# A change to a kernel

A Trainium2 kernel in raw Bass for eight cores. Each change is traced through the code before it is run; then its result is given, and at the end why.

## The inputs

From the reference program:

~~~python
kernel_name = 'mk_decoder_preln_d2_seqx_r4_160f4c'
~~~

The reference program's inputs, by name, type and shape, before any split over the cores:

~~~text
x: float32 [8, 256, 256]
ctx_768: float32 [8, 256, 192]
mask_BxS2_bk0: bool [8, 256]
L0_attn_in_proj_w: float32 [1024, 256]
L0_attn_conv_w: float32 [512, 4]
L0_attn_conv_b: float32 [512]
L0_attn_x_proj_w: float32 [96, 512]
L0_attn_dt_proj_w: float32 [512, 64]
L0_attn_dt_proj_b: float32 [512]
L0_attn_A_log: float32 [512, 16]
L0_attn_D: float32 [512]
L0_attn_conv_w_b: float32 [512, 4]
L0_attn_conv_b_b: float32 [512]
L0_attn_x_proj_w_b: float32 [96, 512]
L0_attn_dt_proj_w_b: float32 [512, 64]
L0_attn_dt_proj_b_b: float32 [512]
L0_attn_A_b_log: float32 [512, 16]
L0_attn_D_b: float32 [512]
L0_attn_out_proj_w: float32 [256, 512]
L0_xattn_ln1_g: float32 [256]
L0_xattn_ln1_b: float32 [256]
L0_xattn_ln2_g: float32 [192]
L0_xattn_ln2_b: float32 [192]
L0_xattn_Wq: float32 [256, 256]
L0_xattn_bq: float32 [256]
L0_xattn_Wk: float32 [192, 256]
L0_xattn_bk: float32 [256]
L0_xattn_Wv: float32 [192, 256]
L0_xattn_bv: float32 [256]
L0_xattn_Wo: float32 [256, 256]
L0_xattn_bo: float32 [256]
L0_ffn_weight: float32 [256, 256]
L1_attn_W_DQ: float32 [256, 32]
L1_attn_b_DQ: float32 [32]
L1_attn_W_UQ: float32 [32, 1024]
L1_attn_b_UQ: float32 [1024]
L1_attn_W_DKV: float32 [256, 32]
L1_attn_b_DKV: float32 [32]
L1_attn_W_UK: float32 [32, 1024]
L1_attn_b_UK: float32 [1024]
L1_attn_W_UV: float32 [32, 1024]
L1_attn_b_UV: float32 [1024]
L1_attn_W_QR: float32 [32, 256]
L1_attn_b_QR: float32 [256]
L1_attn_W_KR: float32 [256, 32]
L1_attn_b_KR: float32 [32]
L1_attn_W_O: float32 [1024, 256]
L1_attn_b_O: float32 [256]
L1_xattn_ln_x_g: float32 [192]
L1_xattn_ln_x_b: float32 [192]
L1_xattn_ln_l_g: float32 [256]
L1_xattn_ln_l_b: float32 [256]
L1_xattn_qn_g: float32 [64]
L1_xattn_kn_g: float32 [64]
L1_xattn_Wq: float32 [256, 256]
L1_xattn_Wkv: float32 [512, 192]
L1_xattn_Wlkv: float32 [512, 256]
L1_xattn_Wo: float32 [256, 256]
L1_xattn_bo: float32 [256]
L1_ffn_U1: float32 [256, 64]
L1_ffn_V1: float32 [64, 1024]
L1_ffn_b1: float32 [1024]
L1_ffn_U2: float32 [1024, 64]
L1_ffn_V2: float32 [64, 256]
L1_ffn_b2: float32 [256]
~~~

## The kernel

This version passes the check below. Parts that the changes do not touch are left out, as marked.

~~~python
from contextlib import ExitStack
import concourse.bass as bass
from concourse import mybir
F32 = mybir.dt.float32
U8 = mybir.dt.uint8
BF16 = mybir.dt.bfloat16
ALU = mybir.AluOpType
ACT = mybir.ActivationFunctionType
AX_X = mybir.AxisListType.X
P = 128
NCORES = 8
SEQ, DM = 256, 256
T = SEQ // P
EPS = 1e-5
BANK = 512
DIN, NSTATE, TAPS, RANK = 512, 16, 4, 64
CH = DIN // P
W = CH * SEQ
PAD = TAPS - 1
# ... lines 20 to 35 left out
NH, DK, LAT, ROPE = 8, 128, 32, 32
KEYW = LAT + ROPE + 1
QROW = 64
DH = 64
H1 = DM // DH
FF, LR = 1024, 64
MASKED = -1e30
PAIRS = NH // 2
QUADS = PAIRS + H1
COLS = {}
# ... lines 46 to 50 left out
ROWS = {"bo0": 0, "bo": DM, "bo1": 2 * DM, "b2": 3 * DM}
NROWS = 4 * DM
# ... lines 53 to 56 left out
CONTEXT = (("lcols", (P, NLCOLS)), ("ctx", (P, T, DC)), ("wk0", (P, 2, E0)), ("wv0", (P, 2, E0)), ("wq0", (P, 2, E0)),
           ("wq0t", (P, 2, DM)), ("wo0", (P, 2, DM)), ("wkv1", (P, 2, 2 * DM)), ("out_w", (P, CH, DM)))
LAYERS = (("wf", (P, 2, DM)), ("w_dq", (P, 2, LAT)), ("w_kv", (P, 2, LAT + ROPE)),
          ("uq_t", (DK, NH, LAT + 1)), ("uk_t", (DK, NH, LAT + 1)), ("uv_t", (DK, NH, LAT)), ("w_o", (DK, NH, DM)),
          ("fold_q", (P, NH, P)), ("wq1", (P, 2, DM)), ("wlkv1", (P, 2, 2 * DM)), ("wo1", (P, 2, DM)),
          ("u1", (P, 2, 2 * LR)), ("v1w", (P, FF // 2)), ("u2", (P, FF // P, LR)), ("v2w", (P, DM)))
# ... lines 63 to 86 left out
def carve(region, shapes):
    views, at = {}, 0
    for name, shape in shapes:
        n = columns(shape)
        view = region[0:shape[0], at:at + n]
# ... lines 92 to 96 left out
        at += n
# ... lines 98 to 100 left out
SEMAPHORES = """x_in head_in in_x_in in_z_in proj_in_0 proj_in_1 context_in layers_in rows_in mask_in
# ... lines 102 to 112 left out
    w_lat lat_mm cq_saved kk_saved ckvn_mm ckvn_saved head_mm head_saved scored maxed max_scaled pexp rinv p_normed p_normed_pool p_turned
    pt_act pt_dve pv_mm o_act o_dve out1_mm
    k1l_mm q1_mm v1l_mm v1l_act v1l_dve k_sq q_sq qss_mm k_ss ms rms k1l_normed k1l_turned q1_saved k1l_act k1l_dve
    gamma_ready p5_mm p5_saved h_mm gelu qt_mm qt_saved y_mm""".split()
def decoder_kernel(nc, dram):
    with ExitStack() as stack:
# ... lines 119 to 128 left out
        wq1, wlkv1, wo1, u1, v1w, u2, v2w = (w[n] for n in "wq1 wlkv1 wo1 u1 v1w u2 v2w".split())
        rows = sb("rows", [P, NROWS])
        mask_u8 = sb("mask_u8", [1, SEQ], U8)
        x_sb = sb("x_sb", [P, T, DM])
# ... lines 133 to 141 left out
        m_norm = sb("m_norm", [P, T, DM])
        norm_t = sb("norm_t", [P, 2, SEQ])
        xc_region = sb("xc_region", [P, 2 * W])
        xc = [xc_region[:, d * W:(d + 1) * W].rearrange("p (c l) -> p c l", c=CH) for d in range(2)]
# ... lines 146 to 149 left out
        soft_region = sb("soft_region", [P, 5 * W])
        delta_region = sb("delta_region", [P, 4 * W])
        delta, du = ([delta_region[:, (2 * i + d) * W:(2 * i + d + 1) * W] for d in range(2)] for i in range(2))
        inject = sb("inject", [P, INJ, W])
        state_region = sb("state", [P, (HBUF - 1) * W])
        state = [state_region[:, k * W:(k + 1) * W] for k in range(HBUF - 1)] + [soft_region[:, 2 * W:3 * W]]
        decay = [b_region[:, 3 * W:4 * W], *(soft_region[:, k * W:(k + 1) * W] for k in (0, 1, 4))]
        ro_region = sb("ro_region", [P, RO * W])
        readout = ro_region[:, :].rearrange("p (k n) -> p k n", k=RO)
        gate = sb("gate", [P, W])
# ... lines 160 to 171 left out
        after_diag = carve(xc_region, (("gq_t", (P, 2, SEQ)), ("vo", (P, T, DM))))
        after_inproj = carve(region["inproj"], (("k1_t", (P, 2, 2 * SEQ)),))
        du_t = [region["inproj"][:, d * W:(d + 1) * W].rearrange("p (t e) -> p t e", t=T) for d in range(2)]
        after_xproj = carve(region["proj"], (("fold_v", (P, 2, DM)), ("q1_sq", (P, 2, SEQ)), ("mask", (P, SEQ))))
# ... lines 176 to 181 left out
        k1c = sb("k1c", [P, T, DM])
# ... lines 183 to 191 left out
        after_soft = {**carve(soft_region, (("buv_rep", (P, NH, P)), ("k_sq", (P, T * DM)))),
                      **carve(soft_region[:, 3 * W:], (("tern", (P, 3, 2 * DM)), ("k_n", (P, T, DM))))}
        tern, buv_rep, k_sq, k_n = (after_soft[n] for n in "tern buv_rep k_sq k_n".split())
        after_scan = {**carve(delta_region, (("pe", (P, 2, 1024)), ("p_t", (P, 2, 1024)))),
                      **carve(b_region, (("h", (P, FF // P, SEQ)), ("qh", (P, NH, SEQ)))),
                      **carve(b_region[:, FF // P * SEQ:], (("pe_late", (P, 2, 1024)),))}
        after_sums = carve(ro_region, (("nrm", (P, T, DM)), ("x_t", (P, 2, SEQ)), ("cq", (P, SEQ)), ("kk", (P, SEQ)), ("o_t", (P, 2, SEQ)),
                                       ("q1_t", (P, 2, SEQ)), ("p5_t", (P, SEQ)), ("qt5", (P, SEQ))))
        nrm, x_t, cq, kk, o_t, q1_t, p5_t, qt5 = (after_sums[n] for n in "nrm x_t cq kk o_t q1_t p5_t qt5".split())
        pe_, p_t, h_sb, qh, pe_late = (after_scan[n] for n in "pe p_t h qh pe_late".split())
        gamma = sb("gamma", [P, 1])
        negm = sb("negm", [P, H1, 4])
        rsum = sb("rsum", [P, T, NH])
        rinv = sb("rinv_sb", [P, T, NH])
        heads_01 = sb("heads_01", [P, 2])
        ckvn = sb("ckvn", [P, T, LAT])
        v1 = sb("v1", [P, 4, DM])
        k_ss = sb("k_ss_sb", [P, 4 * T])
        ms = sb("ms_sb", [P, 2, 4 * T])
        rms = sb("rms_sb", [P, 2, 4 * T])
        q_rms = rms[:, 1, :].rearrange("p (t h) -> p t h", t=T)
        ps = stack.enter_context(nc.psum_tensor("ps", [P, 8 * BANK], F32))
        BK = [ps[:, BANK * i:BANK * (i + 1)] for i in range(8)]
        D = [ps[:, 2 * BANK * i:2 * BANK * (i + 1)] for i in range(4)]
        Y, INJECT = D[0], [D[1], D[2]]
        DT = [D[0], D[2]]
        CB, SPARE = BK[6], BK[7]
# ... lines 219 to 230 stand in the diff
        c_in = [[s[f"c_{way}_{g}"] for g in range(len(C_GROUPS))] for way in ("first", "second")]
        def col(name, c=0, n=P):
            at = COLS[name][0] + c
            return lcols[0:n, at:at + 1]
        def row(name, n=DM):
            return rows[:, ROWS[name]:ROWS[name] + n]
        def half(ap, h):
            return ap[:, h * BANK:(h + 1) * BANK]
        sc_attn0 = float(E0) ** -0.5
        sc_mla = 1.0 / float(DK + ROPE) ** 0.5
        sc_attn1 = float(DH) ** -0.5
        SPARE_JOBS = (("du_0", (4,)), ("du_1", (6,)), ("qb", (8,)), ("c_turn", (10,)), ("k0", (12, 12, 13, 14)),
                      ("v0", (16, 16, 17, 18)), ("gq", (20, 20, 21, 22)), ("kb", (24, 24)), ("vo", (26, 26, 27, 28)))
        JOBS = [*(name for name, _ in SPARE_JOBS), "ternary"]
        FILLED = {step: (name, steps) for name, steps in SPARE_JOBS for step in steps}
        EMPTIED = {min(steps[-1] + DBUF, STEPS - 1): name for name, steps in SPARE_JOBS}
        def job(name):
            return JOBS.index(name)
        block = stack.enter_context(nc.Block())
        @block.sync
        def _(sp):
# ... lines 252 to 255 left out
            for d in range(2):
                for lo, n in ((d * XP, XP), (2 * XP + d * DIN, DIN)):
                    sp.dma_start(region["proj"][:, lo:lo + n], dram["proj"][:, lo:lo + n]).then_inc(s[f"proj_in_{d}"], 16)
            sp.dma_start(region["inproj"][:, IN_X:2 * IN_X], dram["inproj"][:, IN_X:2 * IN_X]).then_inc(s["in_z_in"], 16)
            for d in range(2):
# ... lines 261 to 263 left out
                for g, (lo, hi) in enumerate(C_GROUPS):
                    src = c_dram[d:d + 1, lo:hi, :].partition_broadcast(P).rearrange("p a n l -> p (a n) l")
                    if d:
                        sp.wait_ge(s["read_pool"], hi)
                    sp.dma_start(c_rows[:, lo:hi, :], src).then_inc(c_in[d][g], 16)
# ... lines 269 to 278 left out
        def _(pool):
# ... lines 280 to 291 left out
            def soft_times_x(h):
                pool.wait_ge(s["delta_ready"], 2 + h + 1)
                pool.tensor_tensor(half(du[1], h), half(delta[1], h), half(xc_region[:, W:2 * W], h), ALU.mult).then_inc(s["du_ready"], 1)
# ... lines 295 to 311 left out
            def read_out(step):
                d, n = step // NSTATE, state_of(step)
                for g, (lo, hi) in enumerate(C_GROUPS):
                    if n == lo:
# ... lines 316 to 349 left out
            def add_bias(n, name):
                pool.wait_ge(s["normed"], T * n + T)
                pool.tensor_tensor(x_sb[:, :, :], x_sb[:, :, :], row(name).unsqueeze(1).broadcast_to([P, T, DM]), ALU.add).then_inc(s["x_biased"], 1)
# ... lines 353 to 368 left out
            for head in range(H1 - 1):
# ... lines 370 to 377 left out
        def _(act):
# ... lines 379 to 382 left out
            act.activation(norm_t[:, 0, :], BK[6][:, 0:SEQ], ACT.Copy).then_inc(s["norm_t_saved"], 1)
            act.preload_act_table(ACT.Silu)
            act.wait_ge(s["pads"], 2 * CH + 1)
            def conv_first(d, c):
                at = PAD * 2 if d else 0
                act.activation(xc[d][:, c, :], xpad[c][:, at:at + SEQ], ACT.Identity, bias=cols[:, d, C_CONVB + c:C_CONVB + c + 1],
# ... lines 389 to 402 left out
            act.activation(xdbl[0:XD, 0, :], BK[6][0:XD, 0:SEQ], ACT.Copy).then_inc(s["xdbl_saved"], 1)
# ... lines 404 to 410 left out
            def copy(dst, src, **more):
                return act.activation(dst, src, ACT.Identity if more else ACT.Copy, **more)
            def copy_scaled(dst, src, scale):
                return act.activation(dst, src, ACT.Copy, scale=scale)
            def spare(name):
# ... lines 416 to 428 left out
                elif name == "gq":
                    act.wait_ge(s["gq_scaled"], 1)
                    for c in range(2):
                        last = act.activation(gq_t[:, c, :], SPARE[:, c * SEQ:(c + 1) * SEQ], ACT.Copy, scale=g_sc[:, c:c + 1])
# ... lines 433 to 435 left out
                elif name == "kb":
                    last = act.activation(kb_row[:, :], SPARE[0:1, 0:SEQ], ACT.Copy, scale=sc_attn0)
# ... lines 438 to 455 left out
            for step in range(STEPS):
# ... lines 457 to 459 left out
                lo, hi = (1, SEQ) if d == 0 else (0, SEQ - 1)
# ... lines 461 to 470 left out
                for c in range(CH):
                    at = c * NSTATE + state_of(step)
                    if n == 0 and c % 2 == 0:
                        act.wait_ge(s["delta_ready"], 2 * d + c // 2 + 1)
                    last = act.activation(chunks(decay[step % DBUF])[:, c, lo:hi], chunks(delta[d])[:, c, lo:hi], ACT.Exp,
                                          scale=a_neg[:, d, at:at + 1])
# ... lines 477 to 489 left out
            copy(gated[:, 0, :, :].rearrange("p c k -> p (c k)"), half(D[2], 0)).then_inc(s["gated_act"], 1)
            act.wait_ge(s["k1c_mm"], 1)
            copy(k1c[:, :, :].rearrange("p t d -> p (t d)"), SPARE)
            act.activation(c_sq[:, :], SPARE, ACT.Square).then_inc(s["k1c_saved"], 1)
            def turned(n, g=None, b=None):
                act.wait_ge(s["turned"], T * n + 1)
                if g is None:
                    act.activation(x_t[:, :, 0:P], BK[4][:, 0:2 * P].rearrange("p (c k) -> p c k", c=2), ACT.Copy).then_inc(s["turned_act"], 1)
                else:
                    act.activation(x_t[:, 0, 0:P], BK[4][:, 0:P], ACT.Identity, scale=col(g), bias=col(b))
                    act.activation(x_t[:, 1, 0:P], BK[4][:, P:2 * P], ACT.Identity, scale=col(g, 1), bias=col(b, 1)).then_inc(s["turned_act"], 1)
            def exps(quad, sp, n, keys):
                if quad >= PAIRS:
                    act.wait_ge(s["max_scaled"], quad - PAIRS + 1)
                if 2 <= quad < PAIRS + 2:
                    act.wait_ge(s["p_turned"], quad - 1)
                for r in range(n):
                    if quad < PAIRS:
                        act.wait_ge(s["maxed"], T * quad + r // 2 + 1)
                    c, h = (r // 2, 2 * quad + r % 2) if quad < PAIRS else (r, quad - PAIRS)
# ... lines 510 to 518 stand in the diff
                act.activation(pe_[:, 0, c * SEQ:(c + 1) * SEQ], BK[c][:, 0:SEQ], ACT.Exp,
                               bias=negm[:, 0, c:c + 1], accum_out=rsum[:, c, 0:1]).then_inc(s["exp0"], 1)
            act.wait_ge(s["p0_turned"], 1)
            act.activation(p_t[:, 0, 0:SEQ], BK[6][:, 0:SEQ], ACT.Copy).then_inc(s["p0_act"], 1)
            act.wait_ge(s["k1c_mm"], 2)
            copy(v1[:, 0:2, :].rearrange("p t d -> p (t d)"), BK[4]).then_inc(s["v1c_saved"], 1)
            turned(1)
            act.wait_ge(s["k1c_turned"], 1)
            copy(k1_t[:, :, 0:SEQ], SPARE.rearrange("p (c k) -> p c k", c=2)).then_inc(s["k1c_t_saved"], 1)
            act.wait_ge(s["fold_mm"], 2)
            prod = BK[2][QROW:QROW + LAT + 1, 0:NH * (LAT + 1)].rearrange("p (h n) -> p h n", h=NH)
            act.activation(fold_v[:, :, :].rearrange("p c n -> p (c n)"), BK[6], ACT.Copy).then_inc(s["fold_saved"], 1)
            turned(2)
            act.activation(fold_q[QROW:QROW + LAT + 1, :, 0:LAT], prod[:, :, 0:LAT], ACT.Copy).then_inc(s["fold_saved"], 1)
            act.activation(fold_q[QROW:QROW + LAT + 1, :, KEYW - 1:KEYW], prod[:, :, LAT:LAT + 1], ACT.Copy).then_inc(s["fold_saved"], 1)
            act.wait_ge(s["kones"], 4)
            act.wait_ge(s["lat_mm"], 1)
            act.activation(cq[QROW:QROW + LAT, :], BK[3][QROW:QROW + LAT, 0:SEQ], ACT.Identity,
                           bias=lcols[QROW:QROW + LAT, COLS["bdq"][0]:COLS["bdq"][0] + 1]).then_inc(s["cq_saved"], 1)
            def head_saved(q):
                act.wait_ge(s["head_mm"], q + 1)
                act.activation(qh[:, 2 * q:2 * q + 2, :], half(D[3], q % 2).rearrange("p (h n) -> p h n", h=2), ACT.Copy,
# ... lines 541 to 549 stand in the diff
            exps(0, D[0], 4, SEQ)
            head_saved(2)
            exps(1, D[1], 4, SEQ)
            head_saved(3)
            for q in range(PAIRS):
# ... lines 555 to 561 stand in the diff
            act.wait_ge(s["q1_mm"], 1)
            act.activation(q1_sq[:, :, :].rearrange("p c n -> p (c n)"), BK[7], ACT.Square).then_inc(s["q_sq"], 1)
            act.wait_ge(s["gamma_ready"], 1)
            act.activation(q1_t[:, :, :].rearrange("p c n -> p (c n)"), BK[7], ACT.Copy, scale=gamma[:, 0:1]).then_inc(s["q1_saved"], 1)
            act.wait_ge(s["v1l_mm"], 1)
            act.activation(v1[:, 2, :], BK[4][:, SEQ:2 * SEQ], ACT.Copy).then_inc(s["v1l_act"], 1)
            act.wait_ge(s["k1l_turned"], 1)
            act.activation(k1_t[:, 0, SEQ:2 * SEQ], BK[4][:, 0:SEQ], ACT.Copy).then_inc(s["k1l_act"], 1)
# ... lines 570 to 580 stand in the diff
            act.activation(p5_t[:, :], BK[2][:, 0:SEQ], ACT.Copy).then_inc(s["p5_saved"], 1)
            for i, m in enumerate(H_CHUNKS):
                act.wait_ge(s["h_mm"], i + 1)
                act.activation(h_sb[:, m, :], H_BANKS[i][:, 0:SEQ], ACT.Gelu_apprx_tanh,
                               bias=col("b1", m)).then_inc(s["gelu"], 1)
            act.wait_ge(s["qt_mm"], 1)
            act.activation(qt5[:, :], BK[2][:, SEQ:2 * SEQ], ACT.Copy).then_inc(s["qt_saved"], 1)
        @block.tensor
        def _(pe):
            def rows_times(dst, src_t, weight, lo=0, n=DM, kp=(P, P)):
                for t in range(T):
                    for c in range(2):
                        last = pe.matmul(dst[:, t * n:(t + 1) * n], src_t[0:kp[c], c, t * P:(t + 1) * P], weight[0:kp[c], c, lo:lo + n],
                                         start=c == 0, stop=c == 1)
                return last
            def cols_times(dst, weight, src_t, kp=(P, P)):
                for e in range(2):
                    for c in range(2):
                        last = pe.matmul(dst[:, e * SEQ:(e + 1) * SEQ], weight[0:kp[c], c, e * P:(e + 1) * P], src_t[0:kp[c], c, :],
                                         start=c == 0, stop=c == 1)
                return last
            spin = ones[:, :].bitcast(BF16)
            def keep_warm(n, bank):
                for _ in range(n):
                    pe.matmul(bank[:, 0:SEQ], spin[:, 0:P], spin, start=True, stop=True, skip_group_check=True)
            def turn_rows(banks, src, width=DM):
                for c in range(2):
                    n = min(P, width - c * P)
                    for t in range(T):
                        at = c * SEQ if banks[0] is banks[1] else 0
                        last = pe.transpose(banks[c][0:n, at + t * P:at + (t + 1) * P], src[:, t, c * P:c * P + n], ident[:, :])
                return last
            pe.wait_ge(s["consts"], 2)
            keep_warm(22, BK[6])
# ... lines 615 to 629 left out
            for sums, n in ((1, 6), (2, 6), (3, 6)):
                pe.wait_ge(s["conv_sum"], sums)
                keep_warm(n, BK[6])
# ... lines 633 to 641 left out
            def b_turned(d):
# ... lines 643 to 645 left out
                for t in range(T):
                    at = (d * T + t) * 2 * NSTATE
                    last = pe.transpose(SPARE[:, at:at + 2 * NSTATE], xdbl[RANK:RANK + 2 * NSTATE, d, t * P:(t + 1) * P],
# ... lines 649 to 660 left out
            for sums in (5, 7):
                pe.wait_ge(s["conv_sum"], sums)
                keep_warm(4, BK[6])
# ... lines 664 to 716 left out
            def c_row(step):
# ... lines 718 to 720 left out
                at = RANK + NSTATE + state_of(step)
                pe.matmul(CB[:, 0:SEQ], ident[RANK:RANK + 2 * NSTATE, at:at + 1].broadcast_to([2 * NSTATE, P]),
                          xdbl[RANK:RANK + 2 * NSTATE, step // NSTATE, :], start=True, stop=True).then_inc(s["c_mm"], 1)
            def du_turn(d, h, bank):
                for t in range(T):
                    for i in range(2):
                        last = pe.transpose(bank[:, t * 2 * P + i * P:t * 2 * P + (i + 1) * P], chunks(du[d])[:, 2 * h + i, t * P:(t + 1) * P], ident[:, :])
                return last
            def injected(step, lo, hi):
                for c in range(lo, hi):
# ... lines 731 to 762 left out
            for h in range(2):
                pe.wait_ge(s["du_ready"], h + 1)
                du_turn(0, h, half(D[1], h)).then_inc(s["du_turned"], 1)
# ... lines 766 to 802 left out
            for t in range(T):
                pe.wait_ge(s["gated"], t + 1)
                for c in range(CH):
                    last = pe.transpose(half(D[2], t)[:, c * P:(c + 1) * P], gated_t[:, t * DIN + c * P:t * DIN + (c + 1) * P], ident[:, :])
                last.then_inc(s["gated_turned"], 1)
            for t in range(T):
# ... lines 809 to 812 left out
                for c in range(CH):
                    last = pe.matmul(BK[2 + t][:, 0:DM], gated[:, t, c, :], out_w[:, c, :], start=c == 0, stop=c == CH - 1)
# ... lines 815 to 831 left out
            keep_warm(2, BK[2])
# ... lines 833 to 838 left out
            def context_values(t):
                for c in range(2):
                    last = pe.matmul(BK[4][:, t * DM:(t + 1) * DM], c1_t[0:CK[c], c, t * P:(t + 1) * P], wkv1[0:CK[c], c, DM:2 * DM],
# ... lines 842 to 851 left out
            keep_warm(5, BK[2])
            pe.wait_ge(s["p0_act"], 1)
            pe.wait_ge(s["p0_dve"], 1)
            p0 = p_t[:, 0, 0:2 * SEQ].rearrange("p (k q) -> p k q", k=2)
            for t in range(T):
                for k in range(2):
                    last = pe.matmul(BK[2 + t][:, 0:DM], p0[:, k, t * P:(t + 1) * P], vo[:, k, :], start=k == 0, stop=k == 1)
# ... lines 859 to 862 left out
            for h in range(NH):
                at = h % 4 * LAT
                last = pe.matmul(BK[6][at:at + LAT, h // 4 * DM:(h // 4 + 1) * DM], uv_t[:, h, :], w_o[:, h, :], start=True, stop=True)
            last.then_inc(s["fold_mm"], 1)
            pe.wait_ge(s["x_added"], 2 * T)
            for h in range(NH):
                at = h * (LAT + 1)
                last = pe.matmul(BK[2][QROW:QROW + LAT + 1, at:at + LAT + 1], uq_t[:, h, :], uk_t[:, h, :], start=True, stop=True)
            last.then_inc(s["fold_mm"], 1)
            def bias_through(lo, hi):
                for h in range(lo, hi):
                    last = pe.matmul(BK[3][:, 0:DM], buv_rep[:, h, :], w_o[:, h, :], start=h == 0, stop=h == NH - 1)
# ... lines 875 to 881 left out
            for t in range(T):
                tile_turned(1, t)
                for c in range(2):
                    last = pe.matmul(BK[t][:, 0:DM], x_t[:, c, t * P:(t + 1) * P], wf[:, c, :], start=c == 0, stop=c == 1)
# ... lines 886 to 888 left out
            keep_warm(4, BK[7])
            turn(2)
            keep_warm(4, BK[7])
            pe.wait_ge(s["x_added"], 3 * T)
            pe.wait_ge(s["bias_folded"], 1)
            pe.wait_ge(s["w_lat"], 2)
            for t in range(T):
                tile_turned(2, t)
                for c in range(2):
                    last = pe.matmul(BK[3][0:QROW + LAT, t * P:(t + 1) * P], w_lat[:, c, :], x_t[:, c, t * P:(t + 1) * P], start=c == 0, stop=c == 1)
            last.then_inc(s["lat_mm"], 1)
            def head(q):
                if q >= 2:
                    pe.wait_ge(s["head_saved"], q - 1)
                for hh in range(2):
                    last = pe.matmul(half(D[3], q % 2)[:, hh * SEQ:(hh + 1) * SEQ], fold_q[:, 2 * q + hh, :], cq[:, :], start=True, stop=True)
                last.then_inc(s["head_mm"], 1)
            def score(q):
                if q >= 2:
                    pe.wait_ge(s["pexp"], 4 * (q - 1))
                pe.wait_ge(s["head_saved"], q + 1)
                for c in range(T):
                    for hh in range(2):
                        at = (c * 2 + hh) * SEQ
                        last = pe.matmul(D[q % 2][:, at:at + SEQ], qh[:, 2 * q + hh, c * P:(c + 1) * P], kk[:, :], start=True, stop=True)
                    last.then_inc(s["scored"], 1)
# ... lines 915 to 921 stand in the diff
                for r in range(n):
                    if PAIRS <= quad < QUADS - 1:
                        pe.wait_ge(s["p_normed_pool"], (quad - PAIRS) * n + r + 1)
                    elif quad == QUADS - 1:
                        pe.wait_ge(s["p_normed"], quad_rows(PAIRS) + r + 1)
                    else:
                        pe.wait_ge(s["p_normed"], quad_rows(quad) + r + 1)
                    c, hh = r // (n // 2), r % (n // 2)
                    for kc in range(keys // P):
                        at = (hh * (keys // P) + kc) * SEQ + c * P
                        last = pe.transpose(turned_in(quad)[:, at:at + P], pexp_of(quad)[:, r * keys + kc * P:r * keys + (kc + 1) * P], ident[:, :])
                last.then_inc(s["p_turned"], 1)
            def values(q):
                if q == 0:
                    pe.wait_ge(s["head_saved"], PAIRS)
                pe.wait_ge(s["pt_dve"], q + 1)
                pe.wait_ge(s["pt_act"], q + 1)
                for kc in range(2):
                    for hh in range(2):
                        h = 2 * q + hh
                        at = h % 4 * LAT
                        last = pe.matmul(BK[6 + h // 4][at:at + LAT, 0:SEQ], ckvn[:, kc, :],
                                         p_t[:, q % 2, (hh * 2 + kc) * SEQ:(hh * 2 + kc + 1) * SEQ], start=kc == 0, stop=kc == 1)
                last.then_inc(s["pv_mm"], 1)
# ... lines 946 to 953 left out
            def heads_out(k, weight):
                pe.wait_ge(s["o_act"], k + 1)
                pe.wait_ge(s["o_dve"], k + 1)
                for t in range(T):
                    for c in range(2):
                        last = pe.matmul(BK[2 + t][:, 0:DM], o_t[:, c, t * P:(t + 1) * P], weight[:, c, :], start=c == 0, stop=c == 1)
                    last.then_inc(s["out1_mm"], 1)
            keep_warm(2, BK[0])
# ... lines 962 to 976 left out
            attend(lambda q: turn_p(q, 4, SEQ), score, values, PAIRS)
            heads_out(0, fold_v)
            def mask_rows(heads):
                for c in range(T):
                    for h in heads:
                        pe.matmul(HEAD_BANKS[h][:, c * BANK:(c + 1) * BANK], spin[:, 1::2], mask_rows_bf, start=True, stop=False, skip_group_check=True)
            def score1(heads, lo, hi):
                for c in range(T):
                    for h in heads:
                        at = h % 2 * DH
                        last = pe.matmul(HEAD_BANKS[h][:, c * BANK + lo:c * BANK + hi], q1_t[at:at + DH, h // 2, c * P:(c + 1) * P],
                                         k1_t[at:at + DH, h // 2, lo:hi], start=False, stop=True, skip_group_check=True)
                        if hi > SEQ and c == T - 1:
                            last.then_inc(s["scored"], 1)
            keep_warm(16, BK[4])
# ... lines 992 to 994 left out
            mask_rows((0, 1))
            for t in range(T):
                tile_turned(3, t)
                for c in range(2):
                    last = pe.matmul(BK[6][:, t * DM:(t + 1) * DM], x_t[:, c, t * P:(t + 1) * P], wlkv1[:, c, 0:DM], start=c == 0, stop=c == 1)
            last.then_inc(s["k1l_mm"], 1)
            cols_times(BK[7], wq1, x_t).then_inc(s["q1_mm"], 1)
            for t in range(T):
                for c in range(2):
                    last = pe.matmul(BK[4 + t][:, SEQ:2 * SEQ], x_t[:, c, t * P:(t + 1) * P], wlkv1[:, c, DM:2 * DM], start=c == 0, stop=c == 1)
                last.then_inc(s["v1l_mm"], 1)
            pe.wait_ge(s["head_consts"], 4)
            pe.wait_ge(s["q_sq"], 1)
            pe.wait_ge(s["q1_saved"], 1)
            for t in range(T):
                for c in range(2):
                    at = (t * 2 + c) * 2
                    last = pe.matmul(BK[7][:, at:at + 2], q1_sq[:, c, t * P:(t + 1) * P], heads_01[:, :], start=True, stop=True)
            last.then_inc(s["qss_mm"], 1)
            score1((0, 1), 0, SEQ)
            pe.wait_ge(s["k1l_normed"], 1)
            pe.wait_ge(s["v1l_act"], 1)
            pe.wait_ge(s["v1l_dve"], 1)
            turn_rows(BK[4:6], k_n).then_inc(s["k1l_turned"], 1)
            keep_warm(2, BK[6])
            pe.wait_ge(s["k1l_act"], 1)
# ... lines 1021 to 1049 stand in the diff
            for t in range(T):
                tile_turned(4, t)
                for c in range(2):
                    last = pe.matmul(BK[2][:, t * P:(t + 1) * P], u1[:, c, :], x_t[:, c, t * P:(t + 1) * P], start=c == 0, stop=c == 1)
            last.then_inc(s["p5_mm"], 1)
            pe.wait_ge(s["p5_saved"], 1)
            pe.wait_ge(s["x_added"], 5 * T)
            for i, m in enumerate(H_CHUNKS):
                if i == FF // P - 1:
                    pe.wait_ge(s["gelu"], 1)
                at = i % 2 * LR
                pe.matmul(H_BANKS[i][:, 0:SEQ], v1w[at:at + LR, i // 2 * P:(i // 2 + 1) * P], p5_t[at:at + LR, :],
                          start=True, stop=True).then_inc(s["h_mm"], 1)
            for i, m in enumerate(H_CHUNKS):
                if i % 2 == 0:
                    pe.wait_ge(s["gelu"], i + 2)
                at = i % 2 * LR
                last = pe.matmul(BK[2][at:at + LR, SEQ:2 * SEQ], u2[:, m, :], h_sb[:, m, :], start=i < 2, stop=i >= FF // P - 2)
            last.then_inc(s["qt_mm"], 1)
            pe.wait_ge(s["qt_saved"], 1)
            for t in range(T):
                pe.matmul(BK[4 + t][:, 0:DM], qt5[:, t * P:(t + 1) * P], v2w[:, :], start=True, stop=True).then_inc(s["y_mm"], 1)
        @block.vector
        def _(dve):
# ... lines 1074 to 1092 left out
            def conv(d, c, pair):
                for k in range(1, TAPS):
                    at = PAD * 2 - k if d else k
                    for i in range(2):
                        if k == 1:
                            dve.wait_ge(s["conv_first"], 2 * (c + i) + 2)
                        else:
                            dve.wait_ge(s["conv_step"], pair * 4 + 2 * (k - 2) + i + 1)
                        tap = cols[:, d, C_CONVW + TAPS * (c + i) + k:C_CONVW + TAPS * (c + i) + k + 1]
                        dve.scalar_tensor_tensor(out=xc[d][:, c + i, :], in0=xpad[c + i][:, at:at + SEQ], scalar=tap, in1=xc[d][:, c + i, :],
                                                 op0=ALU.mult, op1=ALU.add).then_inc(s["conv_sum" if k == TAPS - 1 else "conv_step"], 1)
            def strip(d, k):
                at = SEQ - 1 if d else 0
                dve.memset(chunks(decay[k])[:, :, at:at + 1], 0.0).then_inc(s["strip"], 1)
            def soft_times_x(h):
                dve.wait_ge(s["delta_ready"], h + 1)
                dve.tensor_tensor(half(du[0], h), half(delta[0], h), half(xc_region[:, 0:W], h), ALU.mult).then_inc(s["du_ready"], 1)
            def du_t_saved(h):
                dve.wait_ge(s["du_turned"], h + 1)
                dve.tensor_copy(du_t[0][:, :, 2 * h * P:(2 * h + 2) * P], half(D[1], h).rearrange("p (t e) -> p t e", t=T)).then_inc(s["du_t_saved"], 1)
# ... lines 1113 to 1133 left out
            def scan_part(step, lo, hi):
                way = slice(None, None, -1) if step >= NSTATE else slice(None)
                dve.tensor_tensor_scan(state[step % HBUF][:, lo:hi][:, way], decay[step % DBUF][:, lo:hi][:, way], INJECT[step % 2][:, lo:hi][:, way], 0.0,
                                       ALU.mult, ALU.add).then_inc(s["scanned"], 1)
            def scan(step):
                if step == 0:
                    for h in range(2):
                        dve.wait_ge(s["decay_ready"], h + 1)
                        dve.wait_ge(s["injected"], h + 1)
                        scan_part(step, h * BANK, (h + 1) * BANK)
# ... lines 1144 to 1152 left out
                scan_part(step, 0, W)
# ... lines 1154 to 1195 left out
            dve.tensor_copy(gated[:, 1, :, :].rearrange("p c k -> p (c k)"), half(D[2], 1)).then_inc(s["gated_dve"], 1)
# ... lines 1197 to 1206 left out
            for hh in range(2):
                dve.tensor_reduce(heads_01[:, hh:hh + 1], ident[:, hh * DH:(hh + 1) * DH], AX_X, ALU.add).then_inc(s["head_consts"], 1)
            dve.scalar_tensor_tensor(out=gamma[:, :], in0=col("qn"), scalar=sc_attn1, in1=col("kn"), op0=ALU.mult,
                                     op1=ALU.mult).then_inc(s["gamma_ready"], 1)
            def layernorm(n, add=None):
# ... lines 1212 to 1216 left out
                for t in range(T):
                    if add is not None:
# ... lines 1219 to 1231 left out
            def adder(banks, name, done=0):
                def add(t):
                    dve.wait_ge(s[name], done + t + 1)
                    dve.tensor_tensor(x_sb[:, t, :], banks[t][:, 0:DM], x_sb[:, t, :], ALU.add).then_inc(s["x_added"], 1)
                return add
            def turned(n, g=None, b=None):
                dve.wait_ge(s["turned"], T * n + 2)
                if g is None:
# ... lines 1240 to 1246 left out
            dve.tensor_reduce(c_ss[:, :], c_sq[:, :].rearrange("p (a d) -> p a d", d=DH), AX_X, ALU.add).then_inc(s["c_ss"], 1)
            dve.wait_ge(s["c_ss"], 1)
            dve.tensor_scalar(c_ms[:, :], c_ss[:, :], 1.0 / DH, 1e-16, ALU.mult, ALU.max).then_inc(s["c_ms"], 1)
            dve.wait_ge(s["spare_saved"], job("ternary") + 1)
            dve.tensor_scalar(scales[:, 1:2], scales[:, 1:2], 1.0 / (DM * DM), EPS, ALU.mult, ALU.max).then_inc(s["scale_step"], 1)
# ... lines 1252 to 1262 left out
            dve.tensor_copy(p_t[:, 0, SEQ:2 * SEQ], BK[7][:, 0:SEQ]).then_inc(s["p0_dve"], 1)
# ... lines 1264 to 1266 left out
            k_heads = k1c[:, :, :].rearrange("p t (h d) -> p (t h) d", d=DH)
            dve.tensor_tensor(k_heads, k_heads, c_rms[:, :].unsqueeze(2).broadcast_to([P, 4 * T, DH]), ALU.mult).then_inc(s["k1c_normed"], 1)
# ... lines 1269 to 1272 left out
            def add_scaled(t):
                dve.wait_ge(s["out0_mm"], t + 1)
                dve.scalar_tensor_tensor(out=x_sb[:, t, :], in0=BK[2 + t][:, 0:DM], scalar=rinv[:, t, 0:1], in1=x_sb[:, t, :],
# ... lines 1276 to 1281 left out
            dve.tensor_tensor(row("bo"), BK[3][:, 0:DM], row("bo"), ALU.add).then_inc(s["bias_folded"], 1)
# ... lines 1283 to 1288 left out
            def quad_max(quad, sp, n):
                if 2 <= quad < PAIRS:
                    dve.wait_ge(s["pexp"], quad_rows(quad - 1))
                if quad < PAIRS:
                    for c in range(T):
                        dve.wait_ge(s["scored"], T * quad + c + 1)
                        rows_ = half(sp, c).rearrange("p (r k) -> p r k", k=SEQ)
                        dve.tensor_reduce(negm_of(quad)[:, 2 * c:2 * c + 2], rows_, AX_X, ALU.max, negate=True).then_inc(s["maxed"], 1)
                else:
                    head = quad - PAIRS
                    dve.wait_ge(s["scored"], T * PAIRS + head + 1)
                    dve.tensor_reduce(negm_of(quad)[:, 0:n], sp.rearrange("p (r k) -> p r k", r=n), AX_X, ALU.max, negate=True).then_inc(s["maxed"], 1)
                    dve.wait_ge(s["maxed"], T * PAIRS + head + 1)
                    dve.wait_ge(s["rms"], 2)
                    dve.tensor_tensor(negm_of(quad)[:, 0:T], negm_of(quad)[:, 0:T], q_rms[:, :, head], ALU.mult).then_inc(s["max_scaled"], 1)
            def quad_inverse(quad):
                lo, hi = (2 * quad, 2 * quad + 2) if quad < PAIRS else (quad - PAIRS, quad - PAIRS + 1)
                dve.wait_ge(s["pexp"], quad_rows(quad + 1))
                dve.reciprocal(rinv[:, :, lo:hi], rsum[:, :, lo:hi]).then_inc(s["rinv"], 1)
                return lo
            def quad_norm(quad, n, keys):
                lo = quad_inverse(quad)
                dve.wait_ge(s["rinv"], quad + 1)
                for r in range(n):
# ... lines 1313 to 1326 stand in the diff
            quad_max(2, D[0], 4)
            quad_turned(0)
            quad_norm(1, 4, SEQ)
            quad_max(3, D[1], 4)
            quad_turned(1)
            quad_norm(2, 4, SEQ)
# ... lines 1333 to 1339 stand in the diff
            dve.wait_ge(s["k_sq"], 1)
            dve.tensor_reduce(k_ss[:, :], k_sq[:, :].rearrange("p (a d) -> p a d", d=DH), AX_X, ALU.add).then_inc(s["k_ss"], 1)
            dve.wait_ge(s["k_ss"], 1)
            dve.tensor_scalar(ms[:, 0, :], k_ss[:, :], 1.0 / DH, 1e-16, ALU.mult, ALU.max).then_inc(s["ms"], 1)
            dve.wait_ge(s["rms"], 1)
            dve.tensor_tensor(k_n[:, :, :].rearrange("p t (h d) -> p (t h) d", d=DH), BK[6].rearrange("p (a d) -> p a d", d=DH),
                              rms[:, 0, :].unsqueeze(2).broadcast_to([P, 4 * T, DH]), ALU.mult).then_inc(s["k1l_normed"], 1)
            dve.wait_ge(s["v1l_mm"], 2)
            dve.tensor_copy(v1[:, 3, :], BK[5][:, SEQ:2 * SEQ]).then_inc(s["v1l_dve"], 1)
            dve.wait_ge(s["qss_mm"], 1)
            dve.tensor_scalar(ms[:, 1, :], BK[7][:, 0:4 * T], 1.0 / DH, 1e-16, ALU.mult, ALU.max).then_inc(s["ms"], 1)
            dve.wait_ge(s["k1l_turned"], 1)
# ... lines 1352 to 1368 stand in the diff
            dve.wait_ge(s["x_biased"], 4)
            add = adder(BK[4:6], "y_mm")
            for t in range(T):
                add(t)
def quad_rows(quads):
    return 4 * quads if quads <= PAIRS else 4 * PAIRS + 2 * (quads - PAIRS)
def layout(a):
    import numpy as np
    f = {k: np.asarray(v) for k, v in a.items()}
    def two(v):
        k = v.shape[0] // P
        return v.reshape(k, P, -1).transpose(1, 0, 2).reshape(P, -1)
    def column(v):
        v = np.concatenate([v, np.zeros(-len(v) % P, v.dtype)])
        return v.reshape(-1, P).T
    def below(v, n):
        return np.concatenate([v, np.zeros((n - len(v),) + v.shape[1:], v.dtype)])
    def with_bias(wt, b):
        return np.concatenate([wt, b[None]]).reshape(len(wt) + 1, NH, -1)
    m, x0, a1, x1, f1 = "L0_attn_", "L0_xattn_", "L1_attn_", "L1_xattn_", "L1_ffn_"
    ways = ("", "_b")
    cols = np.concatenate([np.concatenate([two(f[m + n]) for n in (
        f"conv_w{v}", f"conv_b{v}", f"D{v}", "A_log" if not v else "A_b_log")], axis=1) for v in ways], axis=1)
# ... lines 1392 to 1403 left out
    parts = {
# ... lines 1405 to 1416 left out
        "wq1": two(f[x1 + "Wq"].T), "wlkv1": two(f[x1 + "Wlkv"].T), "wo1": two(f[x1 + "Wo"].T),
# ... lines 1418 to 1436 left out
def kernel(**inputs):
# ... lines 1438 to 1443 left out
    dram["out"] = nc.dram_tensor("out_dram", (P, T * DM), F32, kind="ExternalOutput").ap()
    decoder_kernel(nc, dram)
    r = _run(nc, [{f"{n}_dram": v for n, v in c.items()} for c in cores], core_ids=list(range(NCORES)))
    outs = [_np.asarray(r.results[b]["out_dram"]).reshape(P, T, DM).transpose(1, 0, 2).reshape(T * P, DM) for b in range(NCORES)]
    return _np.stack(outs)
~~~

## The check

Each version is built for the chip and then run in the instruction-level simulator with its race detector on. The run must end, and the outputs must be finite and agree with the reference within bounds. A version can fail by a data race, a semaphore race, a deadlock, NaN or inf, wrong values, a read of memory that it has not written, or a refusal by the build. The simulator fills memory that was never written with NaN and refuses most reads of bytes that still belong to an earlier tile. The race detector takes semaphore waits and drains, with what follows from them, as order. Queue order serves between TensorE's matmuls and transposes, except in the row-tile case below; on another engine it does not order a compute instruction's write after an earlier compute instruction's read, whatever the distance. It also counts as data races, when nothing orders them, two engines on one PSUM bank and 32-partition quadrant, reads included; two matmuls from different row tiles of one tiling mode into one bank and quadrant; and two Pool instructions in which different Q7 cores both read or both write the same 16 partitions, the cores being counted from each operand's start partition. A wait on an engine's compute instruction covers its earlier compute instructions. Most reads of SBUF or PSUM bytes last written under another tensor's name are refused, padding included.

## Change 1, to the kernel above

~~~diff
--- before.py
+++ after.py
@@ -219,12 +219,18 @@
         xpad = [BK[2 + c][:, 0:ROW] for c in range(CH)]
         TB = D[2]
         def turned_in(quad):
-            return {PAIRS - 1: D[0], PAIRS + 1: HEAD_BANKS[1], PAIRS + 3: HEAD_BANKS[3]}.get(quad, TB)
+            if quad >= PAIRS:
+                return HEAD_BANKS[quad - PAIRS]
+            return D[0] if quad == PAIRS - 1 else TB
+        def turned_to(quad):
+            if quad >= PAIRS + 2:
+                return soft_region[:, 2 * (quad - PAIRS - 2) * W:(2 * (quad - PAIRS - 2) + 1) * W]
+            return p_t[:, quad % 2, :]
         def pexp_of(quad):
             return pe_[:, quad % 2, :] if quad < PAIRS + 2 else pe_late[:, quad % 2, :]
         def negm_of(quad):
             return negm[:, quad % 2 if quad < PAIRS else quad - PAIRS, :]
-        HEAD_BANKS = (D[0], D[1], D[3], D[0])
+        HEAD_BANKS = (D[0], D[1], D[3], D[2])
         H_CHUNKS = [i // 2 + FF // P // 2 * (i % 2) for i in range(FF // P)]
         H_BANKS = [BK[i] for i in (0, 1, 3, 4, 5, 6, 7, 0)]
         c_dram = nc.dram_tensor("c_scratch", [2, NPOOL, SEQ], F32, kind="Internal").ap()
@@ -510,9 +516,9 @@
                     scale = 1.0 if quad < PAIRS else q_rms[:, c, h:h + 1]
                     act.activation(pexp_of(quad)[:, r * keys:(r + 1) * keys], sp[:, r * keys:(r + 1) * keys], ACT.Exp, scale=scale,
                                    bias=negm_of(quad)[:, r:r + 1], accum_out=rsum[:, c, h:h + 1]).then_inc(s["pexp"], 1)
-            def heads_out(quads):
-                act.wait_ge(s["pv_mm"], quads)
-                act.activation(o_t[:, 0, :], BK[6][:, 0:SEQ], ACT.Copy).then_inc(s["o_act"], 1)
+            def heads_out(products, bank):
+                act.wait_ge(s["pv_mm"], products)
+                act.activation(o_t[:, 0, :], bank[:, 0:SEQ], ACT.Copy).then_inc(s["o_act"], 1)
             turned(0)
             for c in range(T):
                 act.wait_ge(s["max0"], c + 1)
@@ -541,9 +547,9 @@
                                scale=sc_mla).then_inc(s["head_saved"], 1)
             def quad_turned(quad):
                 act.wait_ge(s["p_turned"], quad + 1)
-                if quad >= 2:
+                if 2 <= quad < PAIRS:
                     act.wait_ge(s["pv_mm"], quad - 1)
-                act.activation(p_t[:, quad % 2, 0:BANK], turned_in(quad)[:, 0:BANK], ACT.Copy).then_inc(s["pt_act"], 1)
+                act.activation(turned_to(quad)[:, 0:BANK], turned_in(quad)[:, 0:BANK], ACT.Copy).then_inc(s["pt_act"], 1)
             act.wait_ge(s["rinv0"], 1)
             head_saved(0)
             head_saved(1)
@@ -555,7 +561,7 @@
                 quad_turned(q)
                 if q + 2 < PAIRS:
                     exps(q + 2, D[q % 2], 4, SEQ)
-            heads_out(PAIRS)
+            heads_out(PAIRS, BK[6])
             turned(3, "lnl_g", "lnl_b")
             act.wait_ge(s["k1l_mm"], 1)
             act.activation(k_sq[:, :], BK[6], ACT.Square).then_inc(s["k_sq"], 1)
@@ -570,11 +576,10 @@
             exps(PAIRS, HEAD_BANKS[0], 2, 2 * SEQ)
             exps(PAIRS + 1, HEAD_BANKS[1], 2, 2 * SEQ)
             exps(PAIRS + 2, HEAD_BANKS[2], 2, 2 * SEQ)
-            quad_turned(PAIRS)
             exps(PAIRS + 3, HEAD_BANKS[3], 2, 2 * SEQ)
-            for h in range(1, H1):
-                quad_turned(PAIRS + h)
-            heads_out(QUADS)
+            quad_turned(PAIRS + 2)
+            heads_out(PAIRS + 1, BK[0])
+            quad_turned(PAIRS + 3)
             act.preload_act_table(ACT.Gelu_apprx_tanh)
             turned(4)
             act.wait_ge(s["p5_mm"], 1)
@@ -915,7 +920,8 @@
             def turn_p(quad, n, keys):
                 if turned_in(quad) is not TB:
                     pe.wait_ge(s["pexp"], quad_rows(quad if quad < PAIRS else quad + 1))
-                    keep_warm(3, turned_in(quad))
+                    if quad <= PAIRS:
+                        keep_warm(3 if quad < PAIRS else 8, turned_in(quad))
                 elif quad:
                     pe.wait_ge(s["pt_dve"], quad)
                     pe.wait_ge(s["pt_act"], quad)
@@ -1021,29 +1027,33 @@
             score1((0, 1), SEQ, 2 * SEQ)
             pe.wait_ge(s["ms"], 2)
             pe.wait_ge(s["k1l_dve"], 1)
-            mask_rows((2,))
-            score1((2,), 0, 2 * SEQ)
-            keep_warm(8, BK[4])
-            pe.wait_ge(s["pexp"], quad_rows(PAIRS + 1))
-            mask_rows((3,))
-            score1((3,), 0, 2 * SEQ)
-            def values1(h):
-                quad = PAIRS + h
-                if h == 0:
-                    pe.wait_ge(s["pexp"], quad_rows(PAIRS + 3))
-                pe.wait_ge(s["pt_dve"], quad + 1)
-                pe.wait_ge(s["pt_act"], quad + 1)
-                at = h % 2 * DH
+            mask_rows((2, 3))
+            score1((2, 3), 0, 2 * SEQ)
+            def values1(pair):
                 for kc in range(4):
-                    last = pe.matmul(BK[6 + h // 2][at:at + DH, 0:SEQ], v1[:, kc, h * DH:(h + 1) * DH],
-                                     p_t[:, quad % 2, kc * SEQ:(kc + 1) * SEQ], start=kc == 0, stop=kc == 3)
+                    for hh in range(2):
+                        h = 2 * pair + hh
+                        at = hh * DH
+                        last = pe.matmul(BK[pair][at:at + DH, 0:SEQ], v1[:, kc, h * DH:(h + 1) * DH],
+                                         turned_to(PAIRS + h)[:, kc * SEQ:(kc + 1) * SEQ], start=kc == 0, stop=kc == 3)
                 last.then_inc(s["pv_mm"], 1)
-            for h in range(H1):
-                turn_p(PAIRS + h, 2, 2 * SEQ)
-                if h:
-                    values1(h - 1)
-            values1(H1 - 1)
-            heads_out(1, wo1)
+            def out1_product(t, c):
+                return pe.matmul(BK[2 + t][:, 0:DM], o_t[:, c, t * P:(t + 1) * P], wo1[:, c, :], start=c == 0, stop=c == 1)
+            turn_p(PAIRS, 2, 2 * SEQ)
+            turn_p(PAIRS + 1, 2, 2 * SEQ)
+            pe.wait_ge(s["pt_dve"], PAIRS + 2)
+            values1(0)
+            turn_p(PAIRS + 2, 2, 2 * SEQ)
+            turn_p(PAIRS + 3, 2, 2 * SEQ)
+            pe.wait_ge(s["o_act"], 2)
+            for t in range(T):
+                out1_product(t, 0)
+            pe.wait_ge(s["pt_dve"], QUADS)
+            pe.wait_ge(s["pt_act"], PAIRS + 2)
+            values1(1)
+            pe.wait_ge(s["o_dve"], 2)
+            for t in range(T):
+                out1_product(t, 1).then_inc(s["out1_mm"], 1)
             keep_warm(16, BK[4])
             turn(4)
             keep_warm(2, BK[2])
@@ -1313,14 +1323,15 @@
                     c, h = r // (n // 2), lo + r % (n // 2)
                     p_row = pexp_of(quad)[:, r * keys:(r + 1) * keys]
                     dve.tensor_scalar(p_row, p_row, rinv[:, c, h:h + 1], None, ALU.mult).then_inc(s["p_normed"], 1)
-            def heads_summed(quads):
-                dve.wait_ge(s["pv_mm"], quads)
-                dve.tensor_copy(o_t[:, 1, :], BK[7][:, 0:SEQ]).then_inc(s["o_dve"], 1)
+            def heads_summed(products, bank):
+                dve.wait_ge(s["pv_mm"], products)
+                dve.tensor_copy(o_t[:, 1, :], bank[:, 0:SEQ]).then_inc(s["o_dve"], 1)
             def quad_turned(quad):
                 dve.wait_ge(s["p_turned"], quad + 1)
-                if quad >= 2:
+                if 2 <= quad < PAIRS:
                     dve.wait_ge(s["pv_mm"], quad - 1)
-                dve.tensor_copy(p_t[:, quad % 2, BANK:2 * BANK], turned_in(quad)[:, BANK:2 * BANK]).then_inc(s["pt_dve"], 1)
+                lo = 0 if PAIRS <= quad < PAIRS + 2 else BANK
+                dve.tensor_copy(turned_to(quad)[:, lo:2 * BANK], turned_in(quad)[:, lo:2 * BANK]).then_inc(s["pt_dve"], 1)
             quad_max(0, D[0], 4)
             quad_max(1, D[1], 4)
             quad_norm(0, 4, SEQ)
@@ -1333,7 +1344,7 @@
             quad_norm(3, 4, SEQ)
             quad_turned(2)
             quad_turned(3)
-            heads_summed(PAIRS)
+            heads_summed(PAIRS, BK[7])
             dve.wait_ge(s["x_biased"], 2)
             layernorm(3, adder(BK[2:4], "out1_mm"))
             turned(3, "lnl_g", "lnl_b")
@@ -1352,17 +1363,17 @@
             dve.tensor_copy(k1_t[:, 1, SEQ:2 * SEQ], BK[5][:, 0:SEQ]).then_inc(s["k1l_dve"], 1)
             quad_max(PAIRS, HEAD_BANKS[0], 2)
             quad_max(PAIRS + 1, HEAD_BANKS[1], 2)
+            quad_max(PAIRS + 2, HEAD_BANKS[2], 2)
             quad_inverse(PAIRS)
-            quad_max(PAIRS + 2, HEAD_BANKS[2], 2)
+            quad_max(PAIRS + 3, HEAD_BANKS[3], 2)
             quad_inverse(PAIRS + 1)
-            quad_max(PAIRS + 3, HEAD_BANKS[3], 2)
             quad_turned(PAIRS)
             quad_inverse(PAIRS + 2)
             quad_turned(PAIRS + 1)
             quad_norm(PAIRS + 3, 2, 2 * SEQ)
             quad_turned(PAIRS + 2)
             quad_turned(PAIRS + 3)
-            heads_summed(QUADS)
+            heads_summed(PAIRS + 2, BK[1])
             dve.wait_ge(s["x_biased"], 3)
             layernorm(4, adder(BK[2:4], "out1_mm", T))
             turned(4)
~~~

### Trace

1. The diff, hunk by hunk.
- Names: `turned_in` returns `HEAD_BANKS[quad - PAIRS]` for quads 4 to 7. New `turned_to` uses `p_t`, or `soft_region` for quads 6 and 7. `HEAD_BANKS[3]` goes from `D[0]` to `D[2]`.
- Activation queue: `heads_out` takes a count and a bank. `quad_turned` drops the `pv_mm` wait from quad 4 on. Calls for quads 4 and 5 disappear; those for 6 and 7 stay.
- Tensor queue: `turn_p` changes its warm-up matmuls, scores for heads 2 and 3 are issued together, `values1` works in pairs into `BK[0]` and `BK[1]`, and the output products are split by `c`.
- Vector queue: `heads_summed` takes a bank, `quad_turned` copies both halves for quads 4 and 5, and the maxima and inverses are reordered.

2. Constants. PAIRS = 4, H1 = 4, QUADS = 8, W = 4·256 = 1024, BANK = 512. `D[0]` is banks 0-1, `D[1]` 2-3, `D[2]` 4-5, `D[3]` 6-7. `quad_rows` gives 16 at 4, then 18, 20, 22 and 24 at 8.

3. `turned_to(6)` is `soft_region` columns 0..1023, and `turned_to(7)` is 2048..3071. `after_soft` puts `buv_rep` at 0..1023, `k_sq` at 1024..1535, and `tern` and `k_n` from 3072. Could the write into 0..1023 meet a late read of `buv_rep`? The reads are the tensor engine's `bias_through` products, issued before its later transposes, and the writers wait on `p_turned`, which covers those earlier reads. Columns 2048..3071 held a scan state, long consumed. Name and bounds hold.

4. Scores. `mask_rows((2, 3))` now also writes banks 4 and 5. Are their readers finished? The tensor queue waits for `v1l_act`, `v1l_dve`, `k1l_act` and `k1l_dve`, which are exactly the copies out of `BK[4]` and `BK[5]`. Banks 6 and 7 are closed by `k1l_normed`, `q_sq`, `q1_saved` and `ms` ≥ 2, with `k_sq` covered through `k_ss` and the chain to `k1l_normed`. Heads 2 and 3 use row tiles 0 and 64, but in different bank pairs. For c = 1, head 2 raises `scored` to 11 and head 3 to 12. `quad_max` waits for 8 + head + 1, so 11 and 12 agree.

5. Exponentials. `exps(4)` to `exps(7)` raise `pexp` to 18, 20, 22 and 24. They need `max_scaled` 1 to 4. The vector queue runs `quad_max(4)`, `(5)`, `(6)`, `quad_inverse(4)` (`pexp` ≥ 18), then `quad_max(7)` and `quad_inverse(5)` (≥ 20). None of these waits for a transposition, so the exponentials can all finish.

6. `turn_p(4)`: `turned_in(4)` is `D[0]`, not `TB`, so it waits `pexp` ≥ 18. Eight warm-up matmuls then overwrite 256 columns of bank 0. Is head 0 still being read there? Its maximum precedes `max_scaled` and its exponentials are the ones counted, so both readers are done. The transposes raise `p_turned` to 5. `turn_p(5)` waits `pexp` ≥ 20, works in `D[1]`, and raises it to 6.

7. Vector `quad_turned(4)` and `(5)` have lo = 0, so each copies 1024 columns into `p_t` slot 0 or 1. Was a half of these slots still in use by `values(2)` or `values(3)`? Those matmuls precede the transposes on the tensor queue, whose `p_turned` is waited for. `pt_dve` goes 4 → 5 → 6. The activation engine's earlier writes to the first halves are ordered through the tensor queue's old `pt_act` waits. `values1(0)` waits `pt_dve` ≥ 6, so `BK[0]` has been read before it is rewritten. Its two groups lie in different quadrants (partitions 0-63 and 64-127). `pv_mm` becomes 5, which `heads_out(PAIRS + 1, BK[0])` expects.

8. `turn_p(6)`: `turned_in(6)` is `D[3]`, not `TB`; it waits `pexp` ≥ 22 and then the pool's normed rows. The rinv for head 2 comes from `quad_inverse(6)`, which follows `quad_turned(4)` only. It can run, and `p_turned` reaches 7. The pool's normalising lines are left out; nothing printed blocks them.

9. `turn_p(7)`: which branch is taken? `turned_in(7)` returns `HEAD_BANKS[3]`, the list element `D[2]`. `TB = D[2]` is that same Python object, and the test is `if turned_in(quad) is not TB`. It is false, so the code takes
`elif quad: pe.wait_ge(s["pt_dve"], quad)` and `pe.wait_ge(s["pt_act"], quad)`
with quad = 7. The old dictionary never returned `TB` for an odd upper quad, and quads 4 and 6 used `TB` with the matching `pt_act` counts.

10. Can `pt_dve` reach 7? Vector `quad_turned(6)` waits `p_turned` ≥ 7, already reached, and copies. `quad_norm(7)` in front of it needs `pexp` 24 and rinv 8, both reachable. Yes.

11. Can `pt_act` reach 7? Its increments sit in the activation queue's `quad_turned`. Quads 0 to 3 give 4. Afterwards the queue holds `quad_turned(PAIRS + 2)`, giving 5, then `heads_out`, then `quad_turned(PAIRS + 3)`, giving 6. The diff removed the calls for quads 4 and 5, so the total over the kernel is 6. This agrees with the new `pe.wait_ge(s["pt_act"], PAIRS + 2)`, which also expects at most 6. The 6th increment itself waits `p_turned` ≥ 8, which only `turn_p(7)` raises. At the tensor queue's wait the semaphore stands at 5, and it could never be 7.

12. Could an unseen increment lift it? The helper with `pt_act` is fully in the diff, and the passing version counted 8 increments for 8 quads with `values1` waiting for quad + 1. That leaves no extra one.

13. Remaining places. The `out1_product` calls keep one `out1_mm` increment per t on the last product, so 3 and 4 follow. They come after the blocked wait, as does `values1(1)`. The missing `pexp` wait for `D[2]` likewise sits behind a wait that never opens.

14. Weighing. Steps 3 to 8 close as ordered up to `turn_p(6)`. The wait `pt_act` ≥ 7 is unsatisfiable on every schedule: the tensor engine stops there, activation waits on `p_turned` ≥ 8, and vector waits likewise in `quad_turned(7)`. The forecast is a hang.

Verdict before the run: it deadlocks (chance of passing: 3 in 100).

### Result

The version deadlocked.

~~~text
DeadlockException: Deadlock detected!
simulate(): machine quiescent with 22 timeline(s) still parked — deadlock:
  core 0 I-1963: parked on SemWait { wait: SyncWait { sync_type: semaphore, id: 223, ant_name: Some("pt_act"), wait_mode: sem_ge_imm, wait_value: Some(7), wait_reg: None }, receive_overhead_ns: 12 }
  core 0 I-2571: parked on SemWait { wait: SyncWait { sync_type: semaphore, id: 222, ant_name: Some("p_turned"), wait_mode: sem_ge_imm, wait_value: Some(8), wait_reg: None }, receive_overhead_ns: 7 }
  core 0 I-286: parked on SemWait { wait: SyncWait { sync_type: semaphore, id: 180, ant_name: Some("var"), wait_mode: sem_ge_imm, wait_value: Some(9), wait_reg: None }, receive_overhead_ns: 35 }
  core 0 I-725: parked on SemWait { wait: SyncWait { sync_type: semaphore, id: 222, ant_name: Some("p_turned"), wait_mode: sem_ge_imm, wait_value: Some(8), wait_reg: None }, receive_overhead_ns: 8 }
[cut]
~~~

## Trying a fix

Steps 9 and 11 found it: `I-1963`, parked on `pt_act` ≥ 7, is `turn_p(7)`; `I-2571` and `I-725`, parked on `p_turned` ≥ 8, are the copies behind it. `turn_p` must treat every upper quad as a head bank. The message is cut.

~~~diff
--- before.py
+++ after.py
@@ -919,5 +919,5 @@
                     last.then_inc(s["scored"], 1)
             def turn_p(quad, n, keys):
-                if turned_in(quad) is not TB:
+                if quad >= PAIRS or turned_in(quad) is not TB:
                     pe.wait_ge(s["pexp"], quad_rows(quad if quad < PAIRS else quad + 1))
                     if quad <= PAIRS:
~~~

Quad 7 now waits for `pexp` ≥ 24, which `exps(7)` reaches without any transposition, so `p_turned` can reach 8 and `pt_act` 6. Quads 0 to 6 take the same branch as before. Behind the old stop, `pv_mm` reaches 6, `o_act` and `o_dve` reach 2, and `out1_mm` reaches 4, all as waited for. Banks 0 to 5 have their readers waited for before reuse. The left-out pool lines and a hidden race on `soft_region` remain the risk, and it looks small. Chance of passing: 88 in 100.

The patched version passed the check.

The run confirms that the one changed test removes the deadlock and that no second fault stood behind it in the simulator; the patched version was not run on a chip. The patch cures the fault: quad 7 takes the `pexp` wait that the change left it without, and no overlap or part of the change is given up. The words "without any transposition" hold for the upper quads only: in front of `exps(7)`, `exps(4)` and `exps(5)` wait for `p_turned` ≥ 3 and 4, which the turns of quads 2 and 3 have raised by then. That the two `p_turned` waits are the copies of quad 7 is likely, as the instruction numbers are not tied to printed lines.

## Why change 1 failed

A wait for at least a count opens only if the increments that can come before it reach that count. The rule comes from the code's counts and the message. Before the change, `HEAD_BANKS[3]` was `D[0]`, so quad 7 took the `pexp` branch, and all eight quads raised `pt_act`. A chip would hang too, as the Trainium skill's page "Debugging Trainium Hangs" lists unsatisfiable semaphore waits; not run.

The trace in hindsight. The forecast was right, and by the real cause. Steps 9, 11 and 12 decide it and hold.

Step 8 rested on the left-out pool lines. The stall, which comes after quad 6's turn in the tensor queue, fits its reading that those lines block nothing up to there. The `pexp` wait that step 13 found missing is present in the patched version, because the repaired test restores it. That version's pass also settles, for the simulator, the doubts about the reuse of `soft_region`, `p_t` and banks 0, 1, 4 and 5.

To carry over. When a buffer table gets a new entry, check every identity test on its result, since an alias can select another set of waits. When copies move between engines, recount each semaphore's total against every wait computed from an index.
